# A change to a kernel

A Trainium2 kernel in raw Bass. Each change is traced through the code before it is run; then its result is given, and at the end why.

## The inputs

From the reference program:

~~~python
kernel_name = 'mk_macaron_d2_jaxref_r4_5e682b'
~~~

The reference program's inputs, by name, type and shape:

~~~text
L0_attn_x: float32 [2, 1024, 512]
L0_attn_Wq: float32 [512, 512]
L0_attn_bq: float32 [512]
L0_attn_Wk: float32 [128, 512]
L0_attn_bk: float32 [128]
L0_attn_Wv: float32 [128, 512]
L0_attn_bv: float32 [128]
L0_attn_Wo: float32 [512, 512]
L0_attn_bo: float32 [512]
L0_ffn_gate_w: float32 [512, 1536]
L0_ffn_up_w: float32 [512, 1536]
L0_ffn_down_w: float32 [1536, 512]
L0_ffn_gate_scale: float32 [1536]
L0_ffn_up_scale: float32 [1536]
L0_ffn_down_scale: float32 [512]
L1_attn_w_attn: float32 [512, 1536]
L1_attn_w_proj: float32 [512, 512]
L1_ffn_w_gate: float32 [2048, 512]
L1_ffn_w_up: float32 [2048, 512]
L1_ffn_w_down: float32 [512, 2048]
~~~

## The kernel

This version passes the check below. Parts that the changes do not touch are left out, as marked.

~~~python
from collections import defaultdict
from contextlib import ExitStack
import numpy as np
import concourse.bass as bass
from concourse import mybir
F32 = mybir.dt.float32
F32R = mybir.dt.float32r
F16 = mybir.dt.float16
BF16 = mybir.dt.bfloat16
FP8 = mybir.dt.float8e4
ALU = mybir.AluOpType
ACT = mybir.ActivationFunctionType
AX = mybir.AxisListType
P = 128
# ... lines 15 to 19 left out
CH = 512
NC = TOK // CH
CT = CH // P
HEADS, HD = 16, 32
HPG = P // HD
KV0 = 4
VW = HD + 1
HALF = P // 2
EPS = 1e-5
MASKED = -1e30
FP8_TRN_MAX = 240.0
NAN_SCALE = 3.4e38 / 232.0
P_SCALE_LN = float(np.log(1024.0))
HI, LO = 0, 1
THREE = ((HI, HI), (HI, LO), (LO, HI))
STAGES = ("f0", "a0", "f0", "f1", "a1", "f1")
HIDDEN = {"f0": 1536, "f1": 2048}
WIDE = {"f0": 384, "f1": 256}
GROUPS = {n: HIDDEN[n] // WIDE[n] for n in HIDDEN}
MTS = {n: WIDE[n] // P for n in WIDE}
PARTS = {"f0": 1, "f1": 2}
# ... lines 41 to 47 stand in the diff
    return STAGES[s][0] == "f"
def names_of_group(s, g):
    return "qk" if g == 0 or STAGES[s] == "a1" else "q"
class Beside:
    def __init__(self, plan):
        self.plan, self.waiting, self.running, self.every, self.ticks = plan, [], [], 1, 0
    def tick(self, start=True):
        for job in list(self.running):
            self.advance(job)
        self.ticks += 1
        if start and self.waiting and self.ticks % self.every == 0:
            self.start(self.waiting.pop(0))
    def start(self, job):
        self.running.append(job)
        self.advance(job)
    def advance(self, job):
        self.plan += job.pop(0)
        if not job:
            self.running = [j for j in self.running if j is not job]
    def busy(self, job):
        return any(j is job for j in self.waiting + self.running)
    def finish(self, job):
        while self.busy(job):
            self.tick()
    def flush(self):
        while self.waiting or self.running:
            self.tick()
def make_plan():
    plan = []
    norms, weights = Beside(plan), Beside(plan)
    last_norm = {}
    def tick():
        norms.tick()
        weights.tick()
    def norm(s, c):
# ... lines 83 to 85 left out
        norms.waiting += jobs
# ... lines 87 to 103 left out
    def ffn(s):
        kind = STAGES[s]
        groups, mts = GROUPS[kind], MTS[kind]
        plan.append(("begin", s))
        weights.waiting += ffn_weights(s, 0, ("down",))
        pending = None
        def down(g, c):
            for i in range(CT):
                plan.append(("down", s, g, c, i))
                tick()
        for g in range(groups):
            for c in range(NC):
# ... lines 116 to 119 left out
                if c == 1 or c == 0 and g > 0:
                    weights.flush()
                weights.every = 2 if c > 0 else 1
                if c == 1 and g + 1 < groups:
                    weights.waiting += ffn_weights(s, g + 1, ("gate", "up", "down"))
                if g == groups - 1 and s + 1 < len(STAGES):
                    if c == 1:
                        weights.waiting += first_weights(s + 1)
                    if c > 1:
                        norm(s + 1, c - 2)
                for m in range(mts):
                    plan.append(("gu", s, g, c, m))
                    if m > 0:
                        plan.append(("a_lo", s, g, c, m - 1))
                        tick()
                plan.append(("a_lo", s, g, c, mts - 1))
                tick()
                if pending:
                    down(*pending)
                pending = (g, c)
        down(*pending)
        weights.every = 1
        weights.flush()
        norms.flush()
    def attention(s):
        grouped = STAGES[s] == "a0"
# ... lines 146 to 158 stand in the diff
            first.waiting += group_jobs(0)
# ... lines 160 to 168 stand in the diff
            def row_unit(u):
                n, i = divmod(u, ST)
                if n < HEADS:
                    plan.append(("row", s, b, n, (u - AHEAD) % ST))
                    if i == ST - 1:
                        side.start([[], [("m_tp", s, b, n)], [("m_lo", s, b, n)]])
            if grouped:
                for t in range(ST):
                    plan.append(("bias_x", s, b, t))
            side = Beside(plan)
            if grouped:
                side.waiting += [[[("v_chunk", s, b, c)], [("v_turn", s, b, c)],
                                  [("v_out", s, b, c)]] for c in range(2)]
            else:
                side.waiting += [[[("v_tile", s, b, t)], [("v_out", s, b, t)]]
                                 for t in range(ST)]
            tiles, wait = len(side.waiting), 2
            for u in range(-wait, AHEAD):
                side.tick(start=(u + wait) * tiles // (AHEAD + wait)
                          != (u + wait - 1) * tiles // (AHEAD + wait))
                if u >= 0:
                    row_unit(u)
            side.flush()
            units = HPG * ST
            beside = {}
            last = (HPG - 1) * units
            behind = []
            def times_v(n, jt):
                plan.append(("pv", s, b, n, jt))
                if jt == ST - 1:
                    side.start([[], [("take", s, b, n)], [], [], [("y_turn", s, b, n)],
                                [("y_fin", s, b, n)]])
            for u in range(HEADS * ST):
                n, i = divmod(u, ST)
                g, at = divmod(u, units)
                if at == 0 and g + 1 < HPG:
                    beside.update({u + 2 * k: job for k, job in enumerate(group_jobs(g + 1))})
                if at == 20 and g + 2 < HPG:
                    beside.update({u + 2 * k: job for k, job in
                                   enumerate(group_weights(s, b, g + 2))})
                if u == last + 2:
                    jobs = [split(s, "o", b, k) for k in range(KT)]
                    if b + 1 < BATCH:
                        jobs += group_weights(s, b + 1, 0) + group_weights(s, b + 1, 1)
                    else:
                        jobs += first_weights(s + 1)
                    step = (units - 4) // len(jobs)
                    beside.update({u + step * k: job for k, job in enumerate(jobs)})
                side.tick(start=False)
                row_unit(u + AHEAD)
                for z in range(1 if SEQ - i * P <= CH else 2):
# ... lines 220 to 228 stand in the diff
                    for j, when in enumerate((17, 18, 24, 31)):
                        if at == when:
                            for m in ("q" if grouped else "qk"):
                                plan.append(("stack", s, b, m, g + 1, j))
            for unit in behind:
                times_v(*unit)
            side.flush()
            if b + 1 < BATCH:
                beside_o.waiting += [split(s, "v", b + 1, k) for k in range(v_pieces)]
            for half in range(2):
                if b + 1 < BATCH:
                    norm(s, half + 2)
                else:
                    norm(s + 1, half)
            plan.extend([("y_tp", s, b, 0), ("y_tp", s, b, 1)])
            for t in range(ST):
                if t % 2 == 0 and t + 2 < ST:
                    plan.extend([("y_tp", s, b, t + 2), ("y_tp", s, b, t + 3)])
                norms.tick()
                beside_o.tick()
                plan.append(("oproj", s, b, t))
            norms.flush()
    plan += [("x_in", t) for t in range(CT)]
    norm(0, 0)
    weights.waiting += first_weights(0)
    tick()
    plan += [("x_in", t) for t in range(CT, 2 * CT)]
    tick()
    plan += [("x_in", t) for t in range(2 * CT, NT)]
    while weights.waiting or weights.running or norms.waiting or norms.running:
        tick()
    norm(0, 1)
    for s in range(len(STAGES)):
        (ffn if is_ffn(s) else attention)(s)
    return plan
RAISED = {
    "ln_stats": ("ln_bn", "ln_mv", "ln_ve", "ln_rs", "ln_sh"), "ln_norm": ("ln_nm",),
    "ln_tp": ("ln_tp", "ln_hi"), "ln_lo": ("ln_lo",),
# ... lines 267 to 273 stand in the diff
    "key": ("s_k", "exp"), "e_mask": ("e_mask",), "pv": ("pv",), "take": ("y_take",), "y_turn": ("y_turn",),
    "y_fin": ("y_rec", "y_fin"),
    "y_tp": ("y_tp", "y_hi", "y_lo"), "oproj": ("o_proj", "x_add"),
}
def raised(step):
    kind = step[0]
    if kind == "down":
        return ("down", "dso", "x_pool") if STAGES[step[1]] == "f0" else ("down", "x_add")
    if kind == "piece_out":
        return ("rope", "qk_hi", "qk_lo") if STAGES[step[1]] == "a0" else ("qk_hi", "qk_lo")
    return RAISED.get(kind, ())
class Order:
    def __init__(self, plan):
        counts, kinds = defaultdict(int), defaultdict(int)
        self.value, self.place, self.names = {}, {}, set()
        for step in plan:
            for name in raised(step):
                counts[name] += 1
                self.value[name, step] = counts[name]
                self.names.add(name)
            self.place[step] = kinds[step[0]]
            kinds[step[0]] += 1
    def at(self, name, *step):
        return self.value[name, step]
    def nth(self, *step):
        return self.place[step]
def bank_turns(plan):
    banks, earlier, used = {}, {}, {}
    slots, accs, acc_at = list(range(6)), [6, 7], 0
    for step in plan:
        kind = step[0]
        width = 0
        if kind in ("gu",) or kind == "row" and (step[4] + 1) * P > CH:
            width = 2
        elif kind in ("ln_tp", "piece", "v_tile", "v_chunk", "v_turn", "row", "m_tp", "key",
                      "y_turn", "y_tp") or kind == "down" and step[4] >= 2:
            width = 1
        if width:
            age = {bank: n for n, bank in enumerate(slots)}
            first = min(range(6 - width + 1),
                        key=lambda i: max(age[j] for j in range(i, i + width)))
            mine = list(range(first, first + width))
            for bank in mine:
                slots.remove(bank)
                slots.append(bank)
# ... lines 319 to 324 left out
        earlier[step] = [(used[bank], k) for bank, k in
                         ((b, used.get(b) and banks[used[b]].index(b)) for b in mine)
                         if bank in used]
# ... lines 328 to 330 left out
def strip_turns(plan, size):
    place, before, at = {}, {}, defaultdict(int)
    held = defaultdict(list)
    for step in plan:
# ... lines 335 to 340 left out
        at[key] = end = begin + width
        place[unit] = (begin, end)
        over = [u for u, lo, hi in held[key] if lo < end and hi > begin]
        before[unit] = over[-1] if over else None
        held[key] = [(u, lo, hi) for u, lo, hi in held[key] if not (lo < end and hi > begin)]
        held[key].append((unit, begin, end))
# ... lines 347 to 349 left out
        self.engine, self.met = engine, {}
    def wait_ge(self, sem, value):
        if self.met.get(sem.name, 0) < value:
            self.met[sem.name] = value
            self.engine.wait_ge(sem, value)
def build(nc, a, out):
    plan = make_plan()
    order = Order(plan)
    at, nth = order.at, order.nth
    banks, bank_earlier = bank_turns(plan)
    e32_place, e32_before = strip_turns(plan, E32)
    with ExitStack() as ctx:
        def sbuf(scope, name, shape, dt=F32):
            return scope.enter_context(nc.sbuf_tensor(name, shape, dt))
        sem = {n: ctx.enter_context(nc.semaphore(n)) for n in sorted(order.names)}
# ... lines 365 to 367 left out
        stacked = {n: [ctx.enter_context(nc.semaphore(f"{n}_st{j}")) for j in range(HPG)]
# ... lines 369 to 396 left out
        psum = ctx.enter_context(nc.psum_tensor("psum", [P, 8, 512], F32))
        wflat = wmem[:].rearrange("p a b d -> p (a b d)")
        T = {}
        for s, kind in enumerate(STAGES):
            t = T[s] = {}
            with ExitStack() as sc:
# ... lines 403 to 421 left out
                else:
# ... lines 423 to 425 left out
                    t["kst"] = sbuf(sc, f"{tag}kst", [P, HPG, SEQ], F32R)
                    t["qst"] = sbuf(sc, f"{tag}qst", [P, HPG, SEQ], F32R)
# ... lines 428 to 442 left out
                    with ExitStack() as part:
                        t["vw"].append([sbuf(part, f"{tag}vw0{p}", [P, vp, D], F32R)
                                        for p in range(2)])
                    for b in range(BATCH):
                        with ExitStack() as part:
                            t["e32"].append(sbuf(part, f"{tag}e32{b}", [P, E32]))
                            t["masked"].append([sbuf(part, f"{tag}masked{b}{i}", [P, SEQ], BF16)
                                                for i in range(2)])
                            t["ysb"].append([sbuf(part, f"{tag}ysb{b}{i}", [HALF + VW, CH])
                                             for i in range(2)])
                        with ExitStack() as part:
                            if b + 1 < BATCH:
                                t["vw"].append([sbuf(part, f"{tag}vw{b + 1}{p}", [P, vp, D], F32R)
                                                for p in range(2)])
                            t["yT"].append([[sbuf(part, f"{tag}yT{b}{i}{p}", [P, KT, 2, P], F32R)
# ... lines 458 to 464 left out
        def h_read(s, c):
            if not is_ffn(s) and c >= 2:
                return sem["proj"], at("proj", *last_piece(s, 0, HPG - 1, 2 * (c % 2) + 1))
# ... lines 468 to 474 left out
            return sem["proj"], at("proj", *last_piece(s - 1, 1, HPG - 1, 2 * c + 1))
# ... lines 476 to 489 left out
            return sem[name], at(name, "down", s, g - 1, t // CT, t % CT)
        def w_source(s, name, g, i):
            if is_ffn(s):
                return a[name + STAGES[s][1]][g][:, i * D:(i + 1) * D]
            row = {"q": g[1], "k": g[1], "v": i, "o": i}[name] if name in "qk" else i
            return a[name + STAGES[s][1]][row]
# ... lines 496 to 504 left out
        def w_read(s, name, g, i):
            p = s - 1
            if is_ffn(s):
                if g >= 2:
                    read = [(sem["down"], at("down", "down", s, g - 2, NC - 1, CT - 1))]
# ... lines 510 to 515 left out
                    return [(sem["down"], at("down", "down", p, GROUPS[STAGES[p]] - 2, NC - 1,
                                             CT - 1))]
                return [(sem["proj"], at("proj", *last_piece(p, 1, HPG - 1, 3)))]
# ... lines 519 to 524 left out
                read = [(sem["down"], at("down", "down", p, GROUPS[STAGES[p]] - 2, NC - 1,
                                         CT - 1))]
                return read + [(kept[GROUPS["f0"] - 2], 3 * PIECES * 16)] if p == 0 else read
            if name == "v":
                return [(sem["pv"], at("pv", "pv", s, 0, HEADS - 1, ST - 1))] if g else \
                    [x_done(p, NT - 1)]
            last = [("stack", s, g, n, HPG - 1 if n == "q" or STAGES[s] == "a1" else 0, j)
                    for n in "qk" for j in range(HPG)]
            return [stack_in(*step) for step in last]
        def w_ready(s, name, g):
            if is_ffn(s):
                i = KT * WIDE[STAGES[s]] // D - 1
                if s and STAGES[s] == "f0":
                    return back[name][g % 2], PIECES * 16 * (g // 2 + 1)
                if s == 0:
                    return sem["q_out"], at("q_out", "q_b", s, name, g, i)
                return sem["w_lo"], at("w_lo", "w_split", s, name, g, i)
            i = KT - 1 if name == "o" or name == "v" and STAGES[s] == "a1" else 0
            return sem["w_lo"], at("w_lo", "w_split", s, name, g, i)
        stack_count = defaultdict(int)
        stack_value = {}
# ... lines 546 to 552 stand in the diff
        def k_stack(s, b, n):
            g, j = divmod(n, HPG)
            return ("stack", s, b, "k", g if STAGES[s] == "a1" else 0, j)
        raw_steps = [step for step in plan if step[0] == "w_in"]
        q_steps = [step[1:] for step in plan if step[0] == "q8"]
        def q_set_of(piece):
            return T[0]["q_sets"][nth("q8", *piece) % 3]
        def q_before(piece):
            k = nth("q8", *piece)
            return q_steps[k - 3] if k >= 3 else None
        def kept_of(name, g, i):
            return rounded[("gate", "up", "down").index(name), g, i]
        def all_kept(on):
            for g in range(GROUPS["f0"]):
                on.wait_ge(kept[g], 3 * PIECES * 16)
        def raw_read(k):
            piece = raw_steps[k][1:]
            if STAGES[piece[0]] == "f0":
                return [(sem["q_half"], at("q_half", "q8", *piece)),
                        (sem["q_low"], at("q_low", "q8", *piece))]
# ... lines 573 to 576 left out
        def read_by(step, k):
# ... lines 578 to 580 left out
            if kind == "piece":
                name = "rope" if STAGES[step[1]] == "a0" else "qk_lo"
                return sem[name], at(name, "piece_out", *step[1:])
# ... lines 584 to 589 left out
            if kind == "m_tp":
                return sem["m_lo"], at("m_lo", "m_lo", *step[1:])
            name = {"gu": "prod", "row": "row_max", "key": "exp", "v_chunk": "v_bias",
# ... lines 593 to 596 left out
        tmp_steps = [step for step in plan if step[0] in ("ln_norm", "v_chunk") or
                     step[0] == "piece_out" and STAGES[step[1]] == "a0"]
        tmp_place = {step: k for k, step in enumerate(tmp_steps)}
        def tmp_read(k):
            step = tmp_steps[k]
            name, *reader = {"ln_norm": ("ln_tp", "ln_tp"), "v_chunk": ("v_tp", "v_turn"),
                             "piece_out": ("qk_lo", "piece_out")}[step[0]]
# ... lines 604 to 606 left out
        def head_of(s, n):
            g, j = divmod(n, HPG)
            return (HPG * j + g, j, j) if STAGES[s] == "a0" else (n, j, n)
        def last_v(s):
            return (2 if STAGES[s] == "a0" else ST) - 1
        def halves(ps, width):
            return ps[:, 0:1, 0:width] if width <= CH else ps[:, :, 0:width // 2]
        def key_cols(jt):
            width = SEQ - jt * P
# ... lines 616 to 618 left out
        scale = float(1.0 / np.sqrt(np.float32(HD)))
# ... lines 620 to 622 left out
        def tensor_program(pe):
            on = Waits(pe)
            def bank_of(step):
                for before, k in bank_earlier[step]:
                    on.wait_ge(*read_by(before, k))
                first, n = banks[step][0], len(banks[step])
                return psum[:, first:first + n, :]
            def products(out_, terms, done):
                for n, (w, m) in enumerate(terms):
                    ins = pe.matmul(out_, w, m, start=n == 0, stop=n == len(terms) - 1)
                ins.then_inc(done, 1)
            def ln_tp(s, t):
                on.wait_ge(const, CONSTS)
                on.wait_ge(sem["ln_nm"], at("ln_nm", "ln_norm", s, t))
                ps = bank_of(("ln_tp", s, t))
                buf = tmp_of(("ln_norm", s, t))
                for k in range(KT):
                    ins = pe.transpose(ps[:, 0, k * P:(k + 1) * P], buf[:, k * P:(k + 1) * P],
                                       ident[:])
                ins.then_inc(sem["ln_tp"], 1)
            def gu(s, g, c, m):
# ... lines 644 to 646 left out
                ps = bank_of(("gu", s, g, c, m))
                on.wait_ge(sem["ln_lo"], at("ln_lo", "ln_lo", s, c * CT + CT - 1))
                for i, name in enumerate(("gate", "up")):
                    on.wait_ge(*w_ready(s, name, g))
                    views = [q.rearrange("p (k m) -> p k m", k=KT) for q in T[s]["w"][g % 2][i]]
                    products(ps[:, i, :], [(views[wp][:, k, m * P:(m + 1) * P], h[hp][:, k, :])
                                           for k in range(KT) for wp, hp in pairs], sem[name])
            def down(s, g, c, i):
# ... lines 655 to 657 left out
                ps = bank_of(("down", s, g, c, i))
# ... lines 659 to 662 left out
                products(ps[:, 0, :], [(act_[ap][:, m, i * P:(i + 1) * P], wd[wp][:, m, :])
                                       for m in range(mts) for ap, wp in pairs], sem["down"])
            def piece(s, b, n, g, i):
                first = 0 if n == "q" else 2
                cols = slice(i * CH // 2, (i + 1) * CH // 2)
                ps = bank_of(("piece", s, b, n, g, i))
                on.wait_ge(*w_ready(s, n, (b, g)))
                on.wait_ge(sem["ln_lo"], at("ln_lo", "ln_lo", s, (2 * b + i // 2) * CT + CT - 1))
                wv = [wmem[:, g % 2, first + p, :].rearrange("p (k m) -> p k m", k=KT)
                      for p in range(2)]
                products(ps[:, 0, 0:CH // 2], [(wv[wp][:, k, :], hA[hp][:, k, cols])
                                               for k in range(KT) for wp, hp in THREE],
                         sem["proj"])
            def v_tile(s, b, t):
                ps = bank_of(("v_tile", s, b, t))
# ... lines 678 to 680 left out
                products(ps[:, 0, :], [(hA[hp][:, k, t * P:(t + 1) * P], vw[wp][:, k, :])
                                       for k in range(KT) for wp, hp in THREE], sem["v_mm"])
            def v_chunk(s, b, c):
                ps = bank_of(("v_chunk", s, b, c))
                on.wait_ge(*w_ready(s, "v", b))
                on.wait_ge(sem["ln_lo"], at("ln_lo", "ln_lo", s, (2 * b + c) * CT + CT - 1))
                wv = [q[:, 0, :].rearrange("p (k m) -> p k m", k=KT) for q in T[s]["vw"][b]]
                products(ps[:, 0, :], [(wv[wp][:, k, :], hA[hp][:, k, c * CH:(c + 1) * CH])
                                       for k in range(KT) for wp, hp in THREE], sem["v_mm"])
            def v_turn(s, b, c):
                ps = bank_of(("v_turn", s, b, c))
                buf = tmp_of(("v_chunk", s, b, c))
                on.wait_ge(sem["v_bias"], at("v_bias", "v_chunk", s, b, c))
                for i in range(CT):
                    ins = pe.transpose(ps[:, 0, i * P:(i + 1) * P], buf[:, i * P:(i + 1) * P],
                                       ident[:])
                ins.then_inc(sem["v_tp"], 1)
            def row(s, b, n, i):
                q_st, k_st = T[s]["qst"], T[s]["kst"]
                g, j = divmod(n, HPG)
                width = (i + 1) * P
                cols = max(width, 2 * P)
                pieces = 1 if cols <= CH else 2
                ps = bank_of(("row", s, b, n, i))
                on.wait_ge(*stack_in("stack", s, b, "q", g, j))
# ... lines 706 to 713 stand in the diff
                on.wait_ge(sem["row_max"], at("row_max", "row", s, b, n, LAST_ROW))
                pe.transpose(ps[0:ST, 0, 0:P], T[s]["negmax"][n % 2][:],
                             ident[:]).then_inc(sem["m_tp"], 1)
            def key(s, b, n, jt, z):
                q_st, k_st = T[s]["qst"], T[s]["kst"]
                j = n % HPG
                width, cols, pieces, pw = key_cols(jt)
# ... lines 721 to 728 stand in the diff
                v = T[s]["v"]
                begin, end = e32_place[s, b, n, jt]
                e = T[s]["e32"][b][:, begin:end].rearrange("p (t c q) -> p t c q", c=2, q=HALF)
                _, _, pieces, _ = key_cols(jt)
                if jt == 0:
                    bank_of(("pv", s, b, n, jt))
                bank = banks["pv", s, b, n, 0][0]
                on.wait_ge(sem["v_ones"], at("v_ones", "v_ones", s))
                on.wait_ge(sem["v_out"], at("v_out", "v_out", s, b, last_v(s)))
                on.wait_ge(sem["exp"], at("exp", "key", s, b, n, jt, pieces - 1))
                on.wait_ge(sem["e_mask"], at("e_mask", "e_mask", s, b, n, jt))
                for c in range(2):
                    ins = pe.matmul(psum[c * HALF:c * HALF + VW, bank, jt * HALF:CH],
                                    v[:, jt, kv, :], e[:, :, c, :], start=jt == 0,
                                    stop=jt == ST - 1, skip_group_check=True)
                ins.then_inc(sem["pv"], 1)
            def y_turn(s, b, n):
                ysb = T[s]["ysb"][b][n % 2]
                ps = bank_of(("y_turn", s, b, n))
                on.wait_ge(sem["y_take"], at("y_take", "take", s, b, n))
                for i in range(CT):
                    ins = pe.transpose(ps[:, 0, i * P:i * P + HALF + VW],
                                       ysb[:, i * P:(i + 1) * P],
                                       ident[0:HALF + VW, 0:HALF + VW])
                ins.then_inc(sem["y_turn"], 1)
            def y_tp(s, b, t):
                y = T[s]["y"]
                ps = bank_of(("y_tp", s, b, t))
                on.wait_ge(sem["y_fin"], at("y_fin", "y_fin", s, b, HEADS - 1))
                for k in range(KT):
                    ins = pe.transpose(ps[:, 0, k * P:(k + 1) * P], y[:, t, k * P:(k + 1) * P],
                                       ident[:])
                ins.then_inc(sem["y_tp"], 1)
            def oproj(s, b, t):
                yt, o_w = T[s]["yT"][b][t // 2 % 2], T[s]["o_w"]
                ps = bank_of(("oproj", s, b, t))
                on.wait_ge(sem["y_lo"], at("y_lo", "y_tp", s, b, t // 2 * 2 + 1))
                on.wait_ge(*w_ready(s, "o", b))
                products(ps[:, 0, :], [(yt[yp][:, k, t % 2, :], o_w[wp][k]) for k in range(KT)
                                       for wp, yp in THREE], sem["o_proj"])
            steps = {"ln_tp": ln_tp, "gu": gu, "down": down, "piece": piece, "v_tile": v_tile,
                     "v_chunk": v_chunk, "v_turn": v_turn, "row": row, "m_tp": m_tp, "key": key,
# ... lines 771 to 774 left out
        def scalar_program(act):
# ... lines 776 to 788 left out
            def ln_tp(s, t):
                c = t // CT
                first, _ = banks["ln_tp", s, t][0], 0
                src = psum[:, first, :].rearrange("p (k q) -> p k q", k=KT)
# ... lines 793 to 841 left out
                    on.wait_ge(sem["down"], at("down", "down", s, g2, c2, CT - 1))
# ... lines 843 to 845 left out
            def stage_read(s, b, n, g):
                if g > 0:
                    for j in range(HPG):
# ... lines 849 to 851 left out
            def piece_out(s, b, n, g, i):
                cols = slice(i * CH // 2, (i + 1) * CH // 2)
                dst = T[s]["stage"][n][HI][:, cols]
                stage_read(s, b, n, g)
                if STAGES[s] == "a0":
                    buf = tmp_of(("piece_out", s, b, n, g, i))
                    on.wait_ge(sem["rope"], at("rope", "piece_out", s, b, n, g, i))
                    act.activation(dst, buf[:, 0:CH // 2], ACT.Copy).then_inc(sem["qk_hi"], 1)
                else:
                    src = psum[:, banks["piece", s, b, n, g, i][0], 0:CH // 2]
                    on.wait_ge(sem["proj"], at("proj", "piece", s, b, n, g, i))
                    act.activation(dst, src, ACT.Copy,
# ... lines 864 to 872 left out
            def v_out(s, b, t):
# ... lines 874 to 877 left out
                src = psum[:, banks[fill][0], :].rearrange("p (t h d) -> p t h d", h=kv, d=HD)
# ... lines 879 to 881 left out
                act.activation(T[s]["v"][:, tiles, :, 0:HD], src,
                               ACT.Copy).then_inc(sem["v_out"], 1)
            def m_tp(s, b, n):
                src = psum[0:ST, banks["m_tp", s, b, n][0], 0:P]
                k = nth("m_tp", s, b, n)
                if k >= 2 and n >= 2:
                    on.wait_ge(m_in[n % 2], 32 * (nth("m_lo", s, b, n) // 2))
                on.wait_ge(sem["m_tp"], at("m_tp", "m_tp", s, b, n))
                act.activation(T[s]["mrow"][n % 2][HI][:], src, ACT.Copy).then_inc(sem["m_hi"], 1)
            def key(s, b, n, jt, z):
                width, cols, pieces, pw = key_cols(jt)
                skip = cols - width
                begin_, _ = e32_place[s, b, n, jt]
                src = psum[:, banks["key", s, b, n, jt, z][0], skip:pw]
                before = e32_before[s, b, n, jt]
# ... lines 897 to 900 left out
                on.wait_ge(sem["s_k"], at("s_k", "key", s, b, n, jt, z))
                act.activation(T[s]["e32"][b][:, begin_ + z * pw:begin_ + (z + 1) * pw - skip],
# ... lines 903 to 921 left out
            steps = {"begin": begin, "ln_tp": ln_tp, "w_split": w_split, "q8": q8_, "q_a": q_a,
                     "gu": gu, "ln_norm": ln_norm, "piece_out": piece_out, "v_chunk": v_chunk, "v_out": v_out, "m_tp": m_tp,
# ... lines 924 to 927 left out
        def vector_program(dve):
# ... lines 929 to 995 left out
                    on.wait_ge(sem["down"], at("down", "down", s, g2, c2, CT - 1))
                hi, lo = [q[:, m, :] for q in t["a"][n % 2]]
                on.wait_ge(sem["a_hi"], at("a_hi", "gu", s, g, c, m))
                dve.tensor_tensor(lo, t["prod"][k % 2][:], hi.bitcast(F32),
                                  ALU.subtract).then_inc(sem["a_lo"], 1)
            def down(s, g, c, i):
                step = ("down", s, g, c, i)
                t, tile = T[s], c * CT + i
                src = psum[:, banks[step][0], :]
                if STAGES[s] == "f0":
                    k = nth(*step)
                    before = [b for b in plan_downs[s] if nth(*b) == k - 2]
                    for b in before:
                        on.wait_ge(sem["x_pool"], at("x_pool", *b))
                    on.wait_ge(scales_in, 48 * (1 + (s > 0)))
                    on.wait_ge(sem["down"], at("down", *step))
                    dve.scalar_tensor_tensor(t["dso"][k % 2][:], src, 0.5, t["ds"][:], ALU.mult,
                                             ALU.mult).then_inc(sem["dso"], 1)
                else:
                    on.wait_ge(*x_before(s, g, tile))
                    on.wait_ge(sem["down"], at("down", *step))
# ... lines 1017 to 1029 stand in the diff
                        on.wait_ge(*stack_in("stack", s, b, n, g - 1, j))
                elif b > 0:
                    on.wait_ge(sem["o_proj"], at("o_proj", "oproj", s, b - 1, ST - 1))
            def piece_out(s, b, n, g, i):
                t = T[s]
                step = ("piece_out", s, b, n, g, i)
                cols = slice(i * CH // 2, (i + 1) * CH // 2)
                src = psum[:, banks["piece", s, b, n, g, i][0], 0:CH // 2]
                hi, lo = [q[:, cols] for q in t["stage"][n]]
                if STAGES[s] == "a0":
                    k = tmp_place[step]
                    buf = tmp[k % 2]
                    col = t["bcol"][:, g:g + 1] if n == "q" else t["bcol"][:, 4:5]
                    on.wait_ge(*tmp_read(k - 2))
                    on.wait_ge(bias_in, 6 * 16)
                    on.wait_ge(sem["proj"], at("proj", "piece", s, b, n, g, i))
                    dve.scalar_tensor_tensor(buf[:, 0:CH // 2], src, col, t["rope"][n][:, cols],
                                             ALU.add, ALU.mult).then_inc(sem["rope"], 1)
                    stage_read(s, b, n, g)
                    on.wait_ge(sem["qk_hi"], at("qk_hi", *step))
                    dve.tensor_tensor(lo, buf[:, 0:CH // 2], hi.bitcast(F32),
# ... lines 1051 to 1060 left out
            def row(s, b, n, i):
                step = ("row", s, b, n, i)
                first, k = banks[step][0], len(banks[step])
# ... lines 1064 to 1067 left out
                scores = halves(psum[:, first:first + k, :], width)
# ... lines 1069 to 1077 left out
            def m_lo(s, b, n):
                hi, lo = T[s]["mrow"][n % 2]
                on.wait_ge(sem["m_hi"], at("m_hi", "m_tp", s, b, n))
                if n >= 2:
                    on.wait_ge(m_in[n % 2], 32 * (nth("m_lo", s, b, n) // 2))
                dve.tensor_tensor(lo[:], psum[0:ST, banks["m_tp", s, b, n][0], 0:P],
                                  hi[:].bitcast(F32), ALU.subtract).then_inc(sem["m_lo"], 1)
            def y_fin(s, b, n):
                head, _, _ = head_of(s, n)
# ... lines 1087 to 1091 left out
                dve.reciprocal(rden[:].unsqueeze(3),
                               src[:, :, :, HD:VW]).then_inc(sem["y_rec"], 1)
# ... lines 1094 to 1096 left out
                dve.tensor_tensor(y[:, :, :, head * HD:(head + 1) * HD], src[:, :, :, 0:HD],
                                  rden[:].unsqueeze(3).to_broadcast([P, CT, 2, HD]),
                                  ALU.mult).then_inc(sem["y_fin"], 1)
            def y_tp(s, b, t):
                src = psum[:, banks["y_tp", s, b, t][0], :].rearrange(
                    "p (k t q) -> p k t q", k=KT, t=2)
                half = slice(t % 2 * HALF, (t % 2 + 1) * HALF)
                hi, lo = [q[:, :, :, half] for q in T[s]["yT"][b][t // 2 % 2]]
                if t >= 4:
                    on.wait_ge(sem["o_proj"], at("o_proj", "oproj", s, b, t // 2 * 2 - 3))
                on.wait_ge(sem["y_hi"], at("y_hi", "y_tp", s, b, t))
                dve.tensor_tensor(lo, src, hi.bitcast(F32),
                                  ALU.subtract).then_inc(sem["y_lo"], 1)
            def oproj(s, b, t):
                tile = b * ST + t
                src = psum[:, banks["oproj", s, b, t][0], :]
                if STAGES[s] == "a0":
                    on.wait_ge(sem["x_pool"], at("x_pool", "bias_x", s, b, t))
                else:
                    on.wait_ge(*x_done(s - 1, tile))
                on.wait_ge(sem["o_proj"], at("o_proj", "oproj", s, b, t))
                dve.tensor_tensor(x[:, tile, :], src, x[:, tile, :],
# ... lines 1119 to 1125 stand in the diff
                    steps[kind](*where)
        def gpsimd_program(pool):
            on = Waits(pool)
            pool.memset(ident[:], 0.0).then_inc(const, 1)
            pool.memset(mask_q[:], 0.0).then_inc(const, 1)
            pool.memset(minus_half[:], -0.5).then_inc(const, 1)
            pool.memset(p_scale[:], P_SCALE_LN).then_inc(const, 1)
            pool.memset(minus_max[:], -FP8_TRN_MAX).then_inc(const, 1)
            pool.wait_ge(const, 5)
            pool.affine_select(out=ident[:], in_=ident[:], compare_op=ALU.not_equal, fill=1.0,
                               base=0, pattern=[[-1, P]],
                               channel_multiplier=1).then_inc(const, 1)
            pool.affine_select(out=mask_q[:, SEQ - P:SEQ], in_=mask_q[:, SEQ - P:SEQ],
                               compare_op=ALU.is_ge, fill=MASKED, base=0, pattern=[[-1, P]],
                               channel_multiplier=1).then_inc(const, 1)
            def begin(s):
                if s:
                    on.wait_ge(*x_done(s - 1, NT - 1))
                    all_kept(on)
            def ln_stats(s, t):
# ... lines 1146 to 1151 left out
                                   ALU.pow).then_inc(sem["ln_rs"], 1)
                on.wait_ge(sem["ln_rs"], at("ln_rs", "ln_stats", s, t))
                pool.tensor_scalar(shift[:, t:t + 1], meanvar[:, t, 0:1], rstd[:, t:t + 1], -1.0,
                                   ALU.mult, ALU.mult).then_inc(sem["ln_sh"], 1)
            def w_split(*piece):
                buf, _, _ = raw_of(piece)
                hi, lo = w_place(*piece)
                for free in w_read(*piece):
                    on.wait_ge(*free)
                on.wait_ge(sem["w_hi"], at("w_hi", "w_split", *piece))
                pool.tensor_tensor(lo, buf[:], hi.bitcast(F32),
                                   ALU.subtract).then_inc(sem["w_lo"], 1)
            def down(s, g, c, i):
                if STAGES[s] != "f0":
                    return
                step, tile = ("down", s, g, c, i), c * CT + i
                on.wait_ge(*x_before(s, g, tile))
                on.wait_ge(sem["ln_nm"], at("ln_nm", "ln_norm", s, tile))
                on.wait_ge(sem["dso"], at("dso", *step))
                pool.tensor_tensor(x[:, tile, :], x[:, tile, :], T[s]["dso"][nth(*step) % 2][:],
# ... lines 1172 to 1177 stand in the diff
                on.wait_ge(sem["exp"], at("exp", "key", s, b, n, jt, 0))
                pool.affine_select(out=block, in_=block, compare_op=ALU.is_ge, fill=0.0, base=0,
                                   pattern=[[1, P]],
                                   channel_multiplier=-1).then_inc(sem["e_mask"], 1)
            def bias_x(s, b, t):
                tile = b * ST + t
                on.wait_ge(*x_done(s - 1, tile))
                on.wait_ge(sem["ln_nm"], at("ln_nm", "ln_norm", s, tile))
                on.wait_ge(bias_in, 6 * 16)
# ... lines 1187 to 1193 stand in the diff
                    steps[kind](*where)
        def sync_program(sp):
            on = Waits(sp)
            def begin(s):
                if s:
                    on.wait_ge(*x_done(s - 1, NT - 1))
                    all_kept(on)
                t = T[s]
                if STAGES[s] == "f0":
                    sp.dma_start(t["gs"][:], a["gscale"]).then_inc(scales_in, 16)
                    sp.dma_start(t["us"][:], a["uscale"]).then_inc(scales_in, 16)
                    sp.dma_start(t["ds"][:],
                                 a["dscale"].partition_broadcast(P)).then_inc(scales_in, 16)
                if STAGES[s] == "a0":
                    sp.dma_start(t["rope"]["q"][:], a["rope"][0]).then_inc(bias_in, 16)
                    sp.dma_start(t["rope"]["k"][:], a["rope"][1]).then_inc(bias_in, 16)
                    sp.dma_start(t["bcol"][:, 0:4], a["bq"]).then_inc(bias_in, 16)
                    sp.dma_start(t["bcol"][:, 4:5], a["bk"]).then_inc(bias_in, 16)
                    sp.dma_start(t["bcol"][:, 5:6], a["bv"]).then_inc(bias_in, 16)
                    sp.dma_start(t["bo"][:], a["bo"].partition_broadcast(P)).then_inc(bias_in, 16)
            def x_in_(t):
                sp.dma_start(x[:, t, :], x_rows[t]).then_inc(x_in[t], 16)
            def w_in(*piece):
                buf, landed, _ = raw_of(piece)
                k = nth("w_in", *piece)
                if k >= 2:
                    for free in raw_read(k - 2):
                        on.wait_ge(*free)
                sp.dma_start(buf[:], w_source(*piece)).then_inc(landed, 16)
            def w_keep(s, name, g, i):
                on.wait_ge(sem["q_out"], at("q_out", "q_b", s, name, g, i))
                sp.dma_start(kept_of(name, g, i),
                             w_place(s, name, g, i)[0].bitcast(F32)).then_inc(kept[g], 16)
            def w_back(s, name, g, i):
                for free in w_read(s, name, g, i):
                    on.wait_ge(*free)
                all_kept(on)
                sp.dma_start(w_place(s, name, g, i)[0].bitcast(F32),
                             kept_of(name, g, i)).then_inc(back[name][g % 2], 16)
            def stack(s, b, n, g, j):
                t = T[s]
# ... lines 1235 to 1242 stand in the diff
                    on.wait_ge(sem["s_k"],
                               at("s_k", "key", s, b - 1, (HPG - 1) * HPG + j, ST - 1, 0))
                for r, part in enumerate(order_):
# ... lines 1246 to 1260 stand in the diff
            steps = {"begin": begin, "x_in": x_in_, "w_in": w_in, "w_keep": w_keep,
                     "w_back": w_back, "stack": stack, "m_lo": m_lo}
            for kind, *where in plan:
                if kind in steps:
                    steps[kind](*where)
            for t in range(NT):
                on.wait_ge(*x_done(len(STAGES) - 1, t))
                sp.dma_start(out_rows[t], x[:, t, :]).then_inc(stored, 16)
            sp.wait_ge(stored, 16 * NT)
        with nc.Block() as block:
            block.sync(sync_program)
            block.tensor(tensor_program)
            block.scalar(scalar_program)
            block.vector(vector_program)
            block.gpsimd(gpsimd_program)
def rope_table():
    inv = np.float32(10000.0) ** (np.float32(-2.0) * np.arange(HD // 2, dtype=np.float32)
                                  / np.float32(HD))
    theta = np.arange(SEQ, dtype=np.float32)[:, None] * inv[None, :]
    table = np.tile((np.cos(theta) + np.sin(theta)).T, (2 * HPG, 1)).astype(np.float32)
    return np.stack([table / np.sqrt(np.float32(HD)), table]).astype(np.float32)
def layouts(i):
# ... lines 1283 to 1293 left out
    def regroup(w):
        return w.reshape(*w.shape[:-1], HPG, HPG, HD).swapaxes(-3, -2).reshape(w.shape)
    wa = i["L1_attn_w_attn"]
    return {
# ... lines 1298 to 1305 left out
        "q0": cols(regroup(i["L0_attn_Wq"].T)), "k0": cols(i["L0_attn_Wk"].T),
        "v0": cols(i["L0_attn_Wv"].T), "o0": rows(i["L0_attn_Wo"].T),
        "bq": regroup(i["L0_attn_bq"]).reshape(HPG, P).T, "bk": i["L0_attn_bk"].reshape(P, 1),
# ... lines 1309 to 1324 left out
~~~

## The check

Each version is built for the chip and then run in the instruction-level simulator with its race detector on. The run must end, and the outputs must be finite and agree with the reference within bounds. A version can fail by a data race, a semaphore race, a deadlock, NaN or inf, wrong values, a read of memory that it has not written, or a refusal by the build. The simulator fills memory that was never written with NaN and refuses most reads of bytes that still belong to an earlier tile.

## Change 1, to the kernel above

~~~diff
--- before.py
+++ after.py
@@ -41,7 +41,8 @@
 PIECES = KT * WIDE["f0"] // D
 AHEAD = 12
 FIRST_ROW, LAST_ROW = -AHEAD % ST, (ST - 1 - AHEAD) % ST
-PV_LAG = 3
+PV_BLOCKS, PV_LAG = 4, 2
+STACK = 3 * HD
 E32 = 5632
 CLEAR_UNITS = HPG * ST
 def is_ffn(s):
@@ -146,13 +147,12 @@
         norms.flush()
         plan.append(("begin", s))
         plan.append(("v_ones", s))
+        plan.append(("k_ones", s))
         beside_o = Beside(plan)
         v_pieces = 1 if grouped else KT
         beside_o.waiting += [split(s, "v", 0, k) for k in range(v_pieces)]
         for b in range(BATCH):
-            first, clears = Beside(plan), Beside(plan)
-            if b == 0:
-                clears.waiting += [[[("clear", s, j)]] for j in range(HPG)]
+            first = Beside(plan)
             def group_jobs(g):
                 return [[[("piece", s, b, n, g, i)], [("piece_out", s, b, n, g, i)]]
                         for n in names_of_group(s, g) for i in range(4)]
@@ -160,9 +160,7 @@
             while first.waiting or first.running:
                 first.tick()
                 beside_o.tick()
-                clears.tick()
             beside_o.flush()
-            clears.flush()
             for j in range(HPG):
                 for n in "qk":
                     plan.append(("stack", s, b, n, 0, j))
@@ -220,9 +218,9 @@
                     plan.append(("key", s, b, n, i, z))
                 plan.append(("e_mask", s, b, n, i))
                 behind.append((n, i))
-                if len(behind) > PV_LAG and i % 2 == 1:
-                    times_v(*behind.pop(0))
-                    times_v(*behind.pop(0))
+                if len(behind) == PV_BLOCKS + PV_LAG:
+                    for _ in range(PV_BLOCKS):
+                        times_v(*behind.pop(0))
                 if u in beside:
                     side.start(beside.pop(u))
                 if g + 1 < HPG:
@@ -267,7 +265,7 @@
     "w_split": ("w_hi", "w_lo"), "q8": ("q_half", "q_low"),
     "q_a": ("q_up", "q_down", "q_big"), "q_b": ("q_nan", "q_over", "q_out"),
     "gu": ("gate", "up", "silu", "prod", "a_hi"), "a_lo": ("a_lo",),
-    "clear": ("q_clear", "k_clear", "k_put"), "v_ones": ("v_ones",),
+    "k_ones": ("k_ones",), "v_ones": ("v_ones",),
     "piece": ("proj",), "v_tile": ("v_mm",), "v_chunk": ("v_mm", "v_bias"), "v_turn": ("v_tp",),
     "v_out": ("v_out",), "bias_x": ("x_pool",),
     "row": ("s_q", "row_max"), "m_tp": ("m_tp", "m_hi"), "m_lo": ("m_lo",),
@@ -546,7 +544,7 @@
         for step in plan:
             if step[0] == "stack":
                 n, j = step[3], step[5]
-                stack_count[n, j] += 64 if n == "q" else 48
+                stack_count[n, j] += 48
                 stack_value[step] = stack_count[n, j]
         def stack_in(*step):
             return stacked[step[3]][step[5]], stack_value[step]
@@ -706,8 +704,8 @@
                 on.wait_ge(*stack_in(*k_stack(s, b, n)))
                 pw = cols // pieces
                 for z in range(pieces):
-                    ins = pe.matmul(ps[:, z, 0:pw], q_st[:, j, i * P:(i + 1) * P],
-                                    k_st[:, j, z * pw:(z + 1) * pw], start=True, stop=True)
+                    ins = pe.matmul(ps[:, z, 0:pw], q_st[0:STACK, j, i * P:(i + 1) * P],
+                                    k_st[0:STACK, j, z * pw:(z + 1) * pw], start=True, stop=True)
                 ins.then_inc(sem["s_q"], 1)
             def m_tp(s, b, n):
                 ps = bank_of(("m_tp", s, b, n))
@@ -721,8 +719,9 @@
                 q0 = SEQ - cols
                 ps = bank_of(("key", s, b, n, jt, z))
                 on.wait_ge(m_in[n % 2], 32 * (nth("m_lo", s, b, n) // 2 + 1))
-                pe.matmul(ps[:, 0, 0:pw], k_st[:, j, jt * P:(jt + 1) * P],
-                          q_st[:, j, q0 + z * pw:q0 + (z + 1) * pw], start=True,
+                on.wait_ge(sem["k_ones"], at("k_ones", "k_ones", s))
+                pe.matmul(ps[:, 0, 0:pw], k_st[0:STACK + 2, j, jt * P:(jt + 1) * P],
+                          q_st[0:STACK + 2, j, q0 + z * pw:q0 + (z + 1) * pw], start=True,
                           stop=True).then_inc(sem["s_k"], 1)
             def pv(s, b, n, jt):
                 _, _, kv = head_of(s, n)
@@ -1017,13 +1016,6 @@
                     dve.scalar_tensor_tensor(x[:, tile, :], src, 0.5, x[:, tile, :], ALU.mult,
                                              ALU.add).then_inc(sem["x_add"], 1)
             plan_downs = {s: [p for p in plan if p[:2] == ("down", s)] for s in range(len(STAGES))}
-            def clear(s, j):
-                q_st, k_st = T[s]["qst"], T[s]["kst"]
-                dve.memset(q_st[3 * HD:P, j, :].bitcast(F32), 0.0).then_inc(sem["q_clear"], 1)
-                dve.memset(k_st[3 * HD:P, j, :].bitcast(F32), 0.0).then_inc(sem["k_clear"], 1)
-                on.wait_ge(sem["k_clear"], at("k_clear", "clear", s, j))
-                dve.memset(k_st[3 * HD:3 * HD + 2, j, :].bitcast(F32),
-                           1.0).then_inc(sem["k_put"], 1)
             def stage_read(s, b, n, g):
                 if g > 0:
                     for j in range(HPG):
@@ -1119,7 +1111,7 @@
                                   ALU.add).then_inc(sem["x_add"], 1)
             steps = {"begin": begin, "ln_stats": ln_stats, "ln_lo": ln_lo,
                      "q8": q8_, "q_b": q_b, "gu": gu, "a_lo": a_lo, "down": down,
-                     "clear": clear, "piece_out": piece_out, "row": row, "m_lo": m_lo,
+                     "piece_out": piece_out, "row": row, "m_lo": m_lo,
                      "y_fin": y_fin, "y_tp": y_tp, "oproj": oproj}
             for kind, *where in plan:
                 if kind in steps:
@@ -1172,6 +1164,9 @@
                                    ALU.add).then_inc(sem["x_pool"], 1)
             def v_ones(s):
                 pool.memset(T[s]["v"][:, :, :, HD:VW], 1.0).then_inc(sem["v_ones"], 1)
+            def k_ones(s):
+                pool.memset(T[s]["kst"][STACK:STACK + 2, :, :].bitcast(F32),
+                            1.0).then_inc(sem["k_ones"], 1)
             def e_mask(s, b, n, jt):
                 begin, _ = e32_place[s, b, n, jt]
                 block = T[s]["e32"][b][:, begin:begin + P]
@@ -1187,7 +1182,7 @@
                 pool.tensor_tensor(x[:, tile, :], x[:, tile, :], T[s]["bo"][:],
                                    ALU.add).then_inc(sem["x_pool"], 1)
             steps = {"begin": begin, "ln_stats": ln_stats, "w_split": w_split,
-                     "down": down, "v_ones": v_ones, "bias_x": bias_x,
+                     "down": down, "v_ones": v_ones, "k_ones": k_ones, "bias_x": bias_x,
                      "e_mask": e_mask}
             for kind, *where in plan:
                 if kind in steps:
@@ -1235,8 +1230,6 @@
                 st = t["qst"] if n == "q" else t["kst"]
                 order_ = (HI, LO, HI) if n == "q" else (HI, HI, LO)
                 on.wait_ge(sem["qk_lo"], at("qk_lo", "piece_out", s, b, n, g, 3))
-                on.wait_ge(sem["q_clear"], at("q_clear", "clear", s, j))
-                on.wait_ge(sem["k_put"], at("k_put", "clear", s, j))
                 if g > 0:
                     on.wait_ge(sem["s_k"], at("s_k", "key", s, b, (g - 1) * HPG + j, ST - 1, 0))
                 elif b > 0:
@@ -1246,15 +1239,11 @@
                     sp.dma_start(st[r * HD:(r + 1) * HD, j, :].bitcast(F32),
                                  t["stage"][n][part][j * HD:(j + 1) * HD, :].bitcast(F32)
                                  ).then_inc(stacked[n][j], 16)
-                if n == "q":
-                    sp.dma_start(st[3 * HD:3 * HD + 2, j, :].bitcast(F32),
-                                 t["kst"][P - 2:P, j, :].bitcast(F32)
-                                 ).then_inc(stacked[n][j], 16)
             def m_lo(s, b, n):
                 t, j = T[s], n % HPG
                 ready = (("m_hi", "m_tp"), ("m_lo", "m_lo"))
                 for p, (name, kind) in enumerate(ready):
-                    dst = t["qst"][3 * HD + p:3 * HD + p + 1, j, :].bitcast(F32)
+                    dst = t["qst"][STACK + p:STACK + p + 1, j, :].bitcast(F32)
                     on.wait_ge(sem[name], at(name, kind, s, b, n))
                     sp.dma_start(dst.rearrange("o (i q) -> o i q", q=P),
                                  t["mrow"][n % 2][p][:].bitcast(F32)).then_inc(m_in[n % 2], 16)
~~~

### Trace

1. The hunks, in order.
- Constants: `PV_LAG = 3` becomes `PV_BLOCKS, PV_LAG = 4, 2`; new `STACK = 3 * HD` = 96.
- Plan: one `("k_ones", s)` step per attention stage; the `clears` list and the `clear` steps go.
- Plan: `pv` steps are released four at a time when `behind` holds six.
- `RAISED`: `q_clear`, `k_clear`, `k_put` go; semaphore `k_ones` comes.
- `stack_count`: q stacks count 48, not 64.
- `row`: operands shrink to partitions 0:96.
- `key`: operands shrink to 0:98; new wait on `k_ones`.
- VectorE `clear` is removed.
- GpSimd `k_ones`: memset of `kst[96:98, :, :]` to 1.0.
- SyncE `stack`: two waits on `clear` go; the DMA that zeroed `qst[96:98]` goes.
- SyncE `m_lo`: `3 * HD` renamed `STACK`.

2. Sizes. `units = HPG * ST` and the stack times `(17, 18, 24, 31)` fit 32 units per group, so ST = 8 and SEQ = 1024. This agrees with `jt * HALF:CH` in `pv`: 8 × 64 = 512.

3. Stack counts. Each `stack` now issues three DMAs of `then_inc(stacked[n][j], 16)` for q and for k: 48, equal to `stack_count[n, j] += 48`. Values for one (n, j) run 48, 96, 144 on both sides.

4. Who writes the bytes that `row` reads? Partitions 0:96 of slot j come from `st[r * HD:(r + 1) * HD, j, :]`, r = 0, 1, 2. `row` waits `stack_in("stack", s, b, "q", g, j)` and `stack_in(*k_stack(s, b, n))`. Partitions 98:128 are no longer written and no longer read: the `t["kst"][P - 2:P, j, :]` source went with its DMA.

5. Who writes the bytes that `key` reads? `kst[96:98]` for all j comes from `k_ones`, waited by `at("k_ones", "k_ones", s)`, which is 1 for stage 1 and 2 for stage 4. `qst[96:98, j, :]` comes from `m_lo`, two DMAs of 16, each filling one row of ST × P = 1024 columns, waited by `32 * (nth("m_lo", s, b, n) // 2 + 1)`: 32 for heads 0 and 1, 64 for heads 2 and 3. Partitions 0:96 are covered because `row` of the same head, earlier on TensorE, waited for both stacks. Every byte read has a writer.

6. Values. `row` formerly added ones × zeros from partitions 96:98 and zeros from 98:128; dropping them leaves the same sum. `key` drops only the zero rows 98:128.

7. Is `k_ones` ordered after earlier users of `kst`? GpSimd `begin(s)` waits `x_done(s - 1, NT - 1)` and `all_kept(on)` before it, the same gate as `v_ones`. That neighbour writes `v`, other bytes, so the eight Q7 cores have no cross-instruction read. The stack DMAs write partitions 0:96, disjoint from 96:98. The operand is SBUF, starts at partition 96, viewed as F32 like the removed VectorE memset of the same rows.

8. Waits that went with `clear`. `q_clear` and `k_put` held the stack DMAs behind VectorE's `begin`. For b = 0, g = 0 the wait on `qk_lo` of `piece_out(..., 3)` remains, which VectorE raises after its own `begin(s)`, and SyncE's `begin(s)` waits `x_done(s - 1, NT - 1)` itself.

9. Does `m_lo` of head n overwrite `qst[96:98, j]` while `key` of head n − 4 reads it? Formerly the zeroing DMA stood in between. The q `stack` of group g, slot j, still waits `s_k` of `("key", s, b, (g - 1) * HPG + j, ST - 1, 0)` on SyncE. `row` of head n needs that stack, and `m_lo` follows through `row_max`, `m_tp`, `m_hi`, so the read of head n − 4 is complete. For g = 0, b = 1 the wait on head `(HPG - 1) * HPG + j` of batch 0 does the same. For b = 0 the first write follows `begin`. The earlier `m_lo` write itself landed before those keys started.

10. Matmul shapes. K becomes 96 and 98 from partition 0, both operands alike, in F32R. The Trainium skill, "TensorE: Matmul & The Clock Gate", ties the row tile position to the operands' start partition, here 0 for every `row` and `key`, so no second row tile writes a bank. On K = 98 for F32R the Trainium skill does not say. The output shape, 128 partitions by `pw`, is unchanged.

11. The new `pv` release. After u = 5 `behind` holds six, and units 0–3 go; after u = 9 units 4–7; after u = 61 units 56–59; after u = 125 units 120–123. Units 124–127 leave through `for unit in behind`. Each head gets two bursts, jt 0–3 and jt 4–7, in order. The old rule released 0–1 at u = 3, 2–3 at u = 5, 4–5 at u = 7, 6–7 at u = 9. So jt 6–7 of head n is released at u = 8n + 9 in both versions, and `take`, `y_turn`, `y_fin` start at the same tick. jt 0 moves later, from 8n + 3 to 8n + 5, which leaves more room after `take` of the accumulator's previous user.

12. Can the `e32` strip wrap onto a unit whose `pv` stands later in the plan? That can deadlock: `exp` waits a `pv` placed behind a `key` that needs the bank. `pv` views the strip as `(t c q)` matching columns `jt * HALF:CH`, so unit jt is 1024 − 128·jt wide. The placement lines are left out; the printed ones show a running `at[key]` per key and eviction of overlapped units. Live sets: at `key` of u = 8n + 5, units jt 0–5 total 1024 + 896 + 768 + 640 + 512 + 384 = 4224. At u = 8n + 9, jt 4–7 plus the next jt 0–1 total 1280 + 1920 = 3200. A wrap wastes less than the width of the unit placed, at most 1023: 4224 + 1023 = 5247 ≤ E32 = 5632. A unit therefore overlaps only units whose `pv` is already planned.

13. Does the wait on `over[-1]` cover the other overlapped units? `held` appends in plan order, so `over[-1]` is the newest; `sem["pv"]` counts in TensorE order, and the Trainium skill, "PSUM — Partial Sum Buffer", states that matmuls start and complete in program order. The wait line in ScalarE's `key` is left out. Bank turns are recomputed from the plan, and `pv` takes no rotating slot in the printed kinds.

14. Weighing. No step reached a certain fault. Counts match, every shrunken read has a writer, and the strip holds the longer lag with 385 columns to spare. The riskiest new access is `key` reading `qst[96:98, j]` and `kst[96:98, j]` with no clear beneath them, closed by the `m_in` wait and `on.wait_ge(sem["k_ones"], at("k_ones", "k_ones", s))`, with the overwrite held by the `s_k` wait in `stack`. The residual risk is a build refusal of K = 98 or of the GpSimd memset. The forecast is a pass.

Verdict before the run: it passes the check (chance of passing: 80 in 100).

### Result

The version failed with a data race.

~~~text
RaceCondition: Serialization hazard (Pool instruction with Q7 core 6 writing SBUF partitions 96-111 then Pool instruction with Q7 core 0 writing SBUF partitions 96-111): the earlier instruction is Pool instruction #152 and engine Pool is only synchronized with Pool instructions through #151 when the current instruction issues; two Q7 cores both reading, or both writing, the same 16 SBUF partitions at the same time can corrupt data and hang the Pool engine (seen on trn2 hardware). Make the Pool engine wait for the earlier instruction's completion before it issues the current one.
Earlier instruction:
I-27541 :  PL Memset wait:S[kept3]>=144 out=[dt.float32@s1a0v_set+32:[[1056, 128], [33, 32]]] mode=Const constant=1065353216  update:S[v_ones]++1
Current instruction:
I-27542 :  PL Memset out=[dt.float32@s1a0kst_set+393216:[[4096, 2], [1, 4096]]] mode=Const constant=1065353216  update:S[k_ones]++1
~~~

## Trying a fix

The message names Pool #152, I-27541, the `v_ones` memset over 128 partitions, and the current I-27542, the `k_ones` memset of two partitions, row 393216 / 4096 = 96. Q7 cores are counted from an operand's start partition, so core 6 writes partitions 96-111 in the first and core 0 writes 96 and 97 in the second. Pool is synchronized only through #151. The new `k_ones` in the change sets this off; step 7 looked at bytes and reads, not at which cores share partitions. The slip has a second side: the next Pool instruction, such as `w_split`, can put core 6 back there while core 0 still writes. A repair that keeps the memset on GpSimd needs a completion wait or an explicit drain before and after it. Inside `k_ones`, both cover stages 1 and 4, and all other printed Pool operands start at partition 0.

~~~diff
--- before.py
+++ after.py
@@ -1166,6 +1166,8 @@
                 pool.memset(T[s]["v"][:, :, :, HD:VW], 1.0).then_inc(sem["v_ones"], 1)
             def k_ones(s):
+                on.wait_ge(sem["v_ones"], at("v_ones", "v_ones", s))
                 pool.memset(T[s]["kst"][STACK:STACK + 2, :, :].bitcast(F32),
                             1.0).then_inc(sem["k_ones"], 1)
+                on.wait_ge(sem["k_ones"], at("k_ones", "k_ones", s))
             def e_mask(s, b, n, jt):
                 begin, _ = e32_place[s, b, n, jt]
~~~

`v_ones` stands directly before `k_ones` in the plan, so its count, 1 then 2, proves that all cores finished #152. The wait on `k_ones` holds every later Pool instruction until core 0 is done. Both increments come from instructions already issued on Pool, so neither wait can deadlock, and no count or space changes. The risk left is a fault that the early stop hid, in the new `pv` order, the strip or the rows without clears. A pass is expected. Chance of passing: 84 in 100.

The patched version passed the check.

The run confirms that the two waits together clear the reported hazard and that the check finds no other fault behind it; neither wait was run alone, and the patched version was not run on a chip. The patch cures the fault and keeps the whole change. It gives up the overlap of `k_ones` with the Pool instructions on either side. No other printed Pool operand starts off partition 0; that `ln_stats` and `w_split` fit this rests partly on left-out lines.

## Why change 1 failed

The rule that decides the case comes from the message: two Q7 cores must not both read, or both write, the same 16 partitions at once, even in different tensors. The Trainium skill, "GPSIMD Engine Reference", agrees that consecutive Pool instructions are no barrier between cores.

Before the change, VectorE's `clear` wrote these rows, so `v_ones` had no such neighbour on GpSimd.

The message reports corruption and hangs seen on trn2.

The trace in hindsight. Step 7 visited the pair and dismissed it: "That neighbour writes `v`, other bytes, so the eight Q7 cores have no cross-instruction read." It tested only for a read of shared bytes, and took for granted that two writes to different tensors need no order. It then leaned on the removed VectorE memset, which ran on a different engine.

The printed code was enough to ask more: `kst[STACK:STACK + 2, :, :]` starts at partition 96, directly after a memset of `v[:, :, :, HD:VW]` over all partitions, and `begin(s)` waits only before both.

Step 14 therefore ranked the wrong access as riskiest. Its feared refusals, K = 98 and the GpSimd memset, did not occur, and the patched version keeps both. The counts in steps 3, 5, 11 and 12 recount correctly.

To carry over. When a change brings together Pool compute instructions whose operands start at different partitions, count the Q7 cores from each operand's start and compare the instruction with those before and after it. Where two different cores would both read, or both write, the same group of 16 partitions, look for a completion wait between the two instructions, even if the tensors differ.
